# A change to a kernel

A Trainium2 kernel in raw Bass. Each change is traced through the code before it is run; then its result is given, and at the end why.

## The inputs

From the reference program:

~~~python
kernel_name = 'mk_macaron_d1_jaxref_r8_2dbc9f'
~~~

The reference program's inputs, by name, type and shape:

~~~text
L0_attn_q: float32 [2, 512, 512]
L0_attn_w_qkv: float32 [6144, 512]
L0_attn_w_dense: float32 [512, 4096]
L0_ffn_gate_w: float32 [16, 512]
L0_ffn_w_gate_up: float32 [16, 256, 512]
L0_ffn_w_down: float32 [16, 512, 128]
L0_ffn_shared_w_gate_up: float32 [1024, 512]
L0_ffn_shared_w_down: float32 [512, 512]
~~~

## The kernel

This version passes the check below. Parts that the changes do not touch are left out, as marked.

~~~python
from contextlib import ExitStack
from collections import namedtuple
import concourse.bass as bass
from concourse import mybir
F32 = mybir.dt.float32
F32R = mybir.dt.float32r
U32 = mybir.dt.uint32
I32 = mybir.dt.int32
ALU = mybir.AluOpType
ACT = mybir.ActivationFunctionType
AX_X = mybir.AxisListType.X
P = 128
BATCH, SEQ, HID = 2, 512, 512
TOK = BATCH * SEQ
TT = TOK // P
HC = HID // P
NEXP, INTER = 16, 128
NSH = 4
HALF = TT // BATCH
SLOTS = NSH * BATCH
BEFORE = 6
TILES = (2 * TOK + NEXP * (P - 1)) // P
WORDS = TILES // 4 + 1
LOADED_HALF = NEXP // 2 * 16
EARLY = (1, 8)
RING = 4
GU = HC * 2 * INTER
FRONT = 2 * INTER
FW = GU + HID
KV, G, D = 8, 4, 128
ST = SEQ // P
SCORE_SCALE = float(D) ** -0.5
MASKED = -1.0e30
EPS = 1e-5
TRI = [P * i * (i + 1) // 2 for i in range(ST + 1)]
COL = [0, 512, 896, 1152]
PARTS = ((0, 0), (0, 1), (1, 0))
def build(nc, x_in, ffn_w, gate_w, wq, wkv, wd, out):
    keep = ExitStack()
    with keep:
        def sb(name, shape, dt, stack=keep):
            return stack.enter_context(nc.sbuf_tensor(name, shape, dt))
        def pair(name, shape, stack=keep):
            return [sb(f"{name}_hi", shape, F32R, stack), sb(f"{name}_lo", shape, F32R, stack)]
        def sem(name):
            return keep.enter_context(nc.semaphore(name))
        def sems(prefix, names):
            return namedtuple("Sems", names)(*[sem(f"{prefix}_{n}") for n in names.split()])
        bank = [keep.enter_context(nc.psum_tensor(f"bank{i}", [P, 512], F32)) for i in range(8)]
        x = sb("x", [P, TT, HID], F32)
        xnT = pair("xnT", [P, HC, TOK])
# ... lines 52 to 64 left out
        earlier = sb("earlier", [P, NEXP, NEXP], F32)
# ... lines 66 to 138 left out
        x_rows = nc.dram_tensor("x_rows", [TILES * P, HID], F32).ap()
        y_rows = nc.dram_tensor("y_rows", [TILES * P, HID], F32).ap()
        loaded = sems("loaded", "x0 x1 x2 x3 gate q kv d")
        consts = sems("consts", "mem ident below earlier counts zero causal0 causal")
        NORMS = 3
        norm = [sems(f"norm{n}", "var root mul transposed hi lo") for n in range(NORMS)]
# ... lines 145 to 148 left out
        ffn = [sems(f"ffn{n}", "gu_hi gu_lo dn_hi dn_lo g_mm u_mm silu mul act_hi act_lo d_mm added")
               for n in range(2)]
# ... lines 151 to 156 left out
        att = sems("att", "w_hi w_lo proj_mm proj_hi proj_out s_mm masked exp inv normed t_mm t_hi t_lo "
                          "pv_mm pv_hi pv_lo o_mm added")
        stored = sem("stored")
        def wait(eng, s, value):
            if isinstance(value, int) and value <= 0:
                return
            eng.wait_ge(s, value)
        block = keep.enter_context(nc.Block())
        def norm_bank(n, t):
            if n == 1:
                return t if t < HALF else 2 * (t % 2)
            return 4 + t % 4
        def copies(n, k, count):
            return 16 * (n * len(range(k, TILES, RING)) + count)
        def places(eng, it, loads=False):
            word = eng.value_load(tile_w[0:1, bass.ds(it, 1)], min_val=0, max_val=NEXP ** (RING + 2) - 1)
            at = [(word >> 4 * k & NEXP - 1) * FW for k in range(RING + 2)]
            if not loads:
                return at, None
            return at, [((word >> 4 * k + 3 & 1) + 1) * LOADED_HALF for k in range(RING + 2)]
        def tile_steps(eng, step, loads=False):
            at, there = places(eng, 0, loads)
            for k in range(4):
                step(0, k, at, there)
            with eng.Fori(1, TILES // 4) as it:
                at, there = places(eng, it, loads)
                for k in range(4):
                    step(it, k, at, there)
            at, there = places(eng, TILES // 4, loads)
            for k in range(TILES % 4 + 1):
                step(TILES // 4, k, at, there)
        def exists(s, first, last):
            return first <= s <= last if isinstance(s, int) else True
        def att_slots(eng, slot):
            for k in range(8):
                slot(0, k)
            with eng.Fori(1, KV - 1) as g:
                for k in range(8):
                    slot(g, k)
            for k in range(8 + 1):
                slot(KV - 1, k)
        def att_tail(slot):
            for k in range(8 + 1, 8 + 5):
                slot(KV - 1, k)
        def o_bank(u):
            return bank[(0, 1, 3, 2)[u - UNITS - 1] if isinstance(u, int) and u > UNITS else 2]
        UNITS = KV * BATCH * G
        PROJ_AHEAD = 4
        QPOS = (0, 1, 3, 5)
        def qpos(u, r, among=QPOS):
            return r if isinstance(u, int) and u >= UNITS - G else among[r]
        XPOS = (None, 2, 4, 6)
        def first_cuts(cut, first=0, last=2 + G):
            flat = "p c d -> p (c d)"
            for n, (w, raw) in enumerate([(wks, raw_kv[:, 0]), (wvs, raw_kv[:, 1])]
                                         + [(wqs[r], raw_q[:, r]) for r in range(G)]):
                if first <= n < last:
                    cut(w[0][:].rearrange(flat), w[1][:].rearrange(flat), raw.rearrange(flat), n + 1)
# ... lines 215 to 230 left out
        def _(sp):
            xv = x_in.rearrange("(t p) h -> p t h", p=P)
            def load_x(pair_at):
                s = (loaded.x0, loaded.x1, loaded.x2, loaded.x3)[pair_at]
                part = slice(2 * pair_at, 2 * pair_at + 2)
                sp.dma_start(x[:, part, :], xv[:, part, :]).then_inc(s, 16)
            def load_shared(n, e):
                f = ffn[n]
                if e >= 2:
                    sp.wait_ge(f.dn_hi, e - 1)
                    sp.wait_ge(f.dn_lo, e - 1)
                sp.dma_start(raw_w[e % 2][:], ffn_w[NEXP + e]).then_inc(raw_loaded[e % 2], 16)
            def load_tile(n, it, k):
                j = 4 * it + k
                wait(sp, moe[n].x_mm, j - RING + 1)
                sp.dma_start(xn[:, k, :], x_rows[bass.ds(j * P, P), :]).then_inc(tile_in[k], 16)
            def store_tile(n, it, k):
                j = 4 * it + k
                sp.wait_ge(moe[n].y_out, j + 1)
                sp.dma_start(y_rows[bass.ds(j * P, P), :], xn[:, RING + k, :]).then_inc(tile_out[k], 16)
            def feed_forward(n):
                if n == 1:
                    sp.wait_ge(att.pv_mm, UNITS)
                if n == 0:
                    load_x(0)
                    load_x(1)
                load_shared(n, 0)
                if n == 0:
                    load_x(2)
                    load_x(3)
                    sp.dma_start(gw_raw[:], gate_w).then_inc(loaded.gate, 16)
                load_shared(n, 1)
                if n == 1:
                    sp.wait_ge(att.o_mm, UNITS)
                if n == 0:
                    sp.wait_ge(consts.zero, 1)
                    sp.dma_start(x_rows.rearrange("(j p) h -> p j h", p=P),
                                 experts[:, (NEXP - 1) * FW:(NEXP - 1) * FW + HID].unsqueeze(1).to_broadcast([P, TILES, HID])
                                 ).then_inc(route[n].cleared, 16)
                def load_expert(e):
                    sp.dma_start(experts[:, e * FW:(e + 1) * FW], ffn_w[e]).then_inc(moe[n].weights, 16)
                for e in range(NEXP // 2):
                    if n == 0 and e == 4:
                        load_shared(n, 2)
                    load_expert(e)
                if n == 1:
                    load_shared(n, 2)
                sp.wait_ge(moe[n].weights, LOADED_HALF)
                if n == 0:
                    sp.wait_ge(route[n].cleared, 16)
                for e in range(NEXP // 2, NEXP // 2 + EARLY[n]):
                    load_expert(e)
                load_shared(n, 3)
                sp.wait_ge(route[n].scattered, 2 * TT * 16)
                for k in range(4):
                    load_tile(n, 0, k)
                left = range(NEXP // 2 + EARLY[n], NEXP)
                for e in left[:1]:
                    load_expert(e)
                load_tile(n, 1, 0)
                for e in left[1:3]:
                    load_expert(e)
                load_tile(n, 1, 1)
                for e in left[3:]:
                    load_expert(e)
                for k in range(4):
                    store_tile(n, 0, k)
                    if k < 2:
                        load_tile(n, 1, k + 2)
                with sp.Fori(2, TILES // 4) as it:
                    for k in range(4):
                        load_tile(n, it, k)
                        store_tile(n, it - 1, k)
                last = TILES // 4
                for k in range(4):
                    if k < TILES % 4:
                        load_tile(n, last, k)
                    store_tile(n, last - 1, k)
                for k in range(TILES % 4):
                    store_tile(n, last, k)
# ... lines 311 to 325 left out
            for t in range(TT):
                sp.wait_ge(moe[1].added, 4 * (t // 2) + 3 + t % 2)
                sp.wait_ge(ffn[1].added, HALF * (SLOTS - 2) + t + 1)
                sp.dma_start(out[t * P:(t + 1) * P, :], x[:, t, :]).then_inc(stored, 16)
            sp.wait_ge(stored, TT * 16)
        @block.gpsimd
        def _(pool):
# ... lines 333 to 338 left out
            pool.wait_ge(consts.mem, 5)
            nc.gpsimd.affine_select(out=ident[:], in_=ident[:], compare_op=ALU.not_equal, fill=1.0, base=0,
                                    pattern=[[-1, P]], channel_multiplier=1).then_inc(consts.ident, 1)
            nc.gpsimd.affine_select(out=below[:], in_=below[:], compare_op=ALU.is_gt, fill=0.0, base=0,
                                    pattern=[[1, P]], channel_multiplier=-1).then_inc(consts.below, 1)
            nc.gpsimd.affine_select(out=earlier[:], in_=earlier[:], compare_op=ALU.is_gt, fill=0.0, base=0,
                                    pattern=[[1, NEXP], [-1, NEXP]], channel_multiplier=0).then_inc(consts.earlier, 1)
            nc.gpsimd.tensor_copy(counts[:], counts_i[:]).then_inc(consts.counts, 1)
            def low_gu(n, e):
                pool.wait_ge(ffn[n].gu_hi, e + 1)
                nc.gpsimd.tensor_tensor(wgu[1][:].rearrange("p c k i -> p (c k i)"), raw_w[e % 2][:, 0:GU],
                                        wgu[0][:].bitcast(F32).rearrange("p c k i -> p (c k i)"),
                                        ALU.subtract).then_inc(ffn[n].gu_lo, 1)
            def low_dn(n, e):
                pool.wait_ge(ffn[n].dn_hi, e + 1)
                nc.gpsimd.tensor_tensor(wdn[1][:], raw_w[e % 2][:, GU:FW], wdn[0][:].bitcast(F32),
                                        ALU.subtract).then_inc(ffn[n].dn_lo, 1)
            def routed(n):
                base = n * TILES
                def back(par, at, count):
                    pool.wait_ge(tile_part.back_hi, base + count)
                    nc.gpsimd.tensor_tensor(tback[par][1][:], experts[:, bass.ds(at + FRONT, GU - FRONT)],
                                            tback[par][0][:].bitcast(F32),
                                            ALU.subtract).then_inc(tile_part.back_lo, 1)
                def step(it, k, at, there):
                    j, par = 4 * it + k, k % 2
                    if exists(j, 0, TILES - 2):
                        back(1 - par, at[k + 2], j + 2)
                low_gu(n, NSH - 1)
                back(0, places(pool, 0)[0][1], 1)
                low_dn(n, NSH - 1)
                tile_steps(pool, step)
            def feed_forward(n):
                low_gu(n, 0)
                pool.wait_ge(route[n].rows, 1)
                if n == 0:
                    pool.wait_ge(route[n].cleared, 16)
                for t in range(TT):
                    for m in range(2):
                        nc.gpsimd.indirect_dma_start(
                            out=x_rows, out_offset=bass.IndirectOffsetOnAxis(ap=rows[:, t, m:m + 1], axis=0),
                            in_=xn[:, t, :], in_offset=None).then_inc(route[n].scattered, 16)
                routed(n)
                for k in range(RING):
                    pool.wait_ge(tile_out[k], copies(n + 1, k, 0))
                pool.wait_ge(moe[n].y_mm, TILES)
                for t in range(TT):
                    for m in range(2):
                        nc.gpsimd.indirect_dma_start(
                            out=yg[:, t, m, :], out_offset=None, in_=y_rows,
                            in_offset=bass.IndirectOffsetOnAxis(ap=rows[:, t, m:m + 1], axis=0)
                        ).then_inc(gathered[t], 16)
            def slot(g, k):
                u = 8 * g + k
                r = k % 4
                if exists(u, 0, UNITS - 1):
                    for i in (3, 2, 0, 1):
                        if i == 3:
                            wait(pool, att.inv, u + 1)
                        s = sp_[k % 2][:, TRI[i]:TRI[i + 1]]
                        nc.gpsimd.tensor_tensor(s, s, pinv[k % 2][:, i:i + 1].to_broadcast([P, P * (i + 1)]),
                                                ALU.mult).then_inc(att.normed, 1)
                cuts(g, k, low_part)
            def low_part(hi, lo, raw, count):
                wait(pool, att.w_hi, count)
                nc.gpsimd.tensor_tensor(lo, raw, hi.bitcast(F32), ALU.subtract).then_inc(att.w_lo, 1)
            feed_forward(0)
            pool.wait_ge(moe[0].y_mm, TILES)
# ... lines 407 to 414 left out
        def _(act):
            def roots(n, h):
                act.wait_ge(norm[n].var, h + 1)
                part = slice(HALF * h, HALF * h + HALF)
                nc.scalar.activation(root[:, part], rvar[:, part], ACT.Sqrt).then_inc(norm[n].root, 1)
            def turned_norm(n, h):
                for t in range(HALF * h, HALF * h + HALF):
                    act.wait_ge(norm[n].transposed, t + 1)
                    nc.scalar.activation(xnT[0][:, :, t * P:(t + 1) * P],
                                         bank[norm_bank(n, t)][:].rearrange("p (c t) -> p c t", c=HC),
                                         ACT.Copy).then_inc(norm[n].hi, 1)
            def router(n):
                for b in range(BATCH):
                    act.wait_ge(route[n].logits, b + 1)
                    nc.scalar.activation(logT[b], bank[1 + 2 * b][0:NEXP, :],
                                         ACT.Copy).then_inc(route[n].out, 1)
                act.wait_ge(route[n].sub, 1)
                nc.scalar.activation(lexp[:], lsub[:], ACT.Exp).then_inc(route[n].exp, 1)
            def cut_gu(n, e):
                f = ffn[n]
                act.wait_ge(raw_loaded[e % 2], 16 * (n * NSH // 2 + e // 2 + 1))
                wait(act, f.u_mm, 2 * e)
                nc.scalar.activation(wgu[0][:].rearrange("p c k i -> p (c k i)"), raw_w[e % 2][:, 0:GU],
                                     ACT.Copy).then_inc(f.gu_hi, 1)
            def cut_dn(n, e):
                f = ffn[n]
                wait(act, f.d_mm, 4 * 2 * e)
                nc.scalar.activation(wdn[0][:], raw_w[e % 2][:, GU:FW], ACT.Copy).then_inc(f.dn_hi, 1)
            def shared(n, first, last):
                f = ffn[n]
                for s in range(first, last):
                    par = s % 2
                    act.wait_ge(f.g_mm, s + 1)
                    wait(act, f.act_lo, s - 1)
                    if s == 1:
                        act.wait_ge(route[n].turned, 1)
                    nc.scalar.activation(sg[par][:], bank[par][:], ACT.Silu).then_inc(f.silu, 1)
                    if s % 2 and s // 2 + 1 < NSH:
                        cut_gu(n, s // 2 + 1)
                    act.wait_ge(f.mul, s + 1)
                    wait(act, f.d_mm, 4 * (s - 1))
                    nc.scalar.activation(ab[par][0][:], sg[par][:], ACT.Copy).then_inc(f.act_hi, 1)
                    if s % 2 == 0 and s and s != BEFORE:
                        cut_dn(n, s // 2)
            def routed(n):
                m = moe[n]
                base = n * TILES
                def turned(par, count):
                    act.wait_ge(m.x_mm, count)
                    nc.scalar.activation(xT[par][0][:].rearrange("p c t -> p (c t)"), bank[2 + par][:],
                                         ACT.Copy).then_inc(m.x_out, 1)
                def front(at):
                    nc.scalar.activation(tfront[0][:], experts[:, bass.ds(at, FRONT)],
                                         ACT.Copy).then_inc(tile_part.front_hi, 1)
                def back(par, at, there):
                    act.wait_ge(m.weights, there)
                    nc.scalar.activation(tback[par][0][:], experts[:, bass.ds(at + FRONT, GU - FRONT)],
                                         ACT.Copy).then_inc(tile_part.back_hi, 1)
# ... lines 473 to 490 left out
                back(0, at[1], there[1])
                act.wait_ge(ffn[n].dn_lo, NSH - 1)
                front(at[1])
                turned(0, 1)
                cut_dn(n, BEFORE // 2)
                tile_steps(act, step, loads=True)
            def attention():
                def high_part(hi, lo, raw, count):
                    nc.scalar.activation(hi, raw, ACT.Copy).then_inc(att.w_hi, 1)
                def high_parts(g, k):
                    u = 8 * g + k
                    if k == 3 and exists(u, 0, UNITS - 9):
                        act.wait_ge(loaded.kv, 16 * (g + 2))
                        act.wait_ge(att.proj_mm, PROJ_AHEAD + 7 * (2 * g) + XPOS[2] + 1)
                    if 4 <= k <= 7 and exists(u, 0, UNITS - 9):
                        act.wait_ge(loaded.q, 16 * (g + 2))
                        act.wait_ge(att.proj_mm, PROJ_AHEAD + 7 * (2 * g + (k - 1) // 4) + QPOS[(k - 1) % 4] + 1)
                    if k == 4:
                        act.wait_ge(loaded.d, 16 * (g + 1))
                        wait(act, att.o_mm, u - 4)
                    cuts(g, k, high_part)
                def turned_hi(u, n, lo_col, hi_col, b):
                    act.wait_ge(att.t_mm, 3 * u + n + 1)
                    if n == 0:
                        wait(act, att.pv_mm, u)
                    if n == 2:
                        nc.scalar.activation(pT_last[:], bank[b][:, hi_col - lo_col:hi_col - lo_col + P], ACT.Copy)
                    nc.scalar.activation(pT[0][:, lo_col:hi_col], bank[b][:, 0:hi_col - lo_col],
                                         ACT.Copy).then_inc(att.t_hi, 1)
                def query(src):
                    nc.scalar.activation(q_first[:], src[:, 0:P], ACT.Copy)
                    nc.scalar.activation(qT[0][:, P:], src[:, P:], ACT.Copy).then_inc(att.proj_hi, 1)
                def key(b):
                    nc.scalar.activation(k_first[b][:], bank[0][:, 0:P], ACT.Copy)
                    nc.scalar.activation(kT[b][0][:], bank[0][:], ACT.Copy).then_inc(att.proj_hi, 1)
                def value(b):
                    nc.scalar.activation(v_last[b][:], bank[0][:, 3 * P:], ACT.Copy)
                    nc.scalar.activation(vv[b][0][:, 0:3, :].rearrange("p c d -> p (c d)"), bank[0][:, 0:3 * P],
                                         ACT.Copy).then_inc(att.proj_hi, 1)
# ... lines 530 to 577 left out
            def feed_forward(n):
                roots(2 * n, 0)
                if n == 1:
                    act.wait_ge(att.o_mm, UNITS)
                cut_gu(n, 0)
                turned_norm(2 * n, 0)
                if n == 0:
                    act.wait_ge(loaded.gate, 16)
                    nc.scalar.activation(gw[0][:], gw_raw[:], ACT.Copy).then_inc(route[n].gate_hi, 1)
                roots(2 * n, 1)
                cut_dn(n, 0)
                turned_norm(2 * n, 1)
                shared(n, 0, 1)
                router(n)
                shared(n, 1, BEFORE)
                routed(n)
                shared(n, BEFORE, SLOTS)
# ... lines 595 to 598 left out
        def _(dve):
            def statistics(n, h):
# ... lines 601 to 603 left out
                def then(ins):
                    count[0] += 1
                    ins.then_inc(norm_chain, 1)
                    dve.wait_ge(norm_chain, count[0])
                if n == 1:
                    dve.wait_ge(moe[0].added, 2 * HALF * (h + 1))
                if n == 2:
                    dve.wait_ge(att.added, UNITS - HALF * (1 - h))
                for t in range(HALF * h, HALF * h + HALF):
                    if n == 0 and t % 2 == 0:
# ... lines 614 to 624 left out
            def scaled(n, h, then):
                s = norm[n]
                part = slice(HALF * h, HALF * h + HALF)
                dve.wait_ge(s.root, h + 1)
                then(nc.vector.tensor_tensor(newt[:, part], root[:, part], root[:, part], ALU.mult))
                then(nc.vector.tensor_tensor(newt[:, part], newt[:, part], veps[:, part], ALU.mult))
                then(nc.vector.tensor_scalar(newt[:, part], newt[:, part], -0.5, 1.5, ALU.mult, ALU.add))
                then(nc.vector.tensor_tensor(rstd[:, part], newt[:, part], root[:, part], ALU.mult))
                for t in range(HALF * h, HALF * h + HALF):
                    nc.vector.tensor_scalar(xn[:, t, :], x[:, t, :], mv[:, t, 0:1], rstd[:, t:t + 1], ALU.subtract,
                                            ALU.mult).then_inc(s.mul, 1)
            def normalise(n, h):
                scaled(n, h, statistics(n, h))
            def turned_norm(n, h):
                s = norm[n]
                for t in range(HALF * h, HALF * h + HALF):
                    dve.wait_ge(s.hi, t + 1)
                    nc.vector.tensor_tensor(xnT[1][:, :, t * P:(t + 1) * P],
                                            bank[norm_bank(n, t)][:].rearrange("p (c t) -> p c t", c=HC),
                                            xnT[0][:, :, t * P:(t + 1) * P].bitcast(F32),
                                            ALU.subtract).then_inc(s.lo, 1)
            def router(n):
                s = route[n]
                count = [0]
                def then(ins):
                    count[0] += 1
                    ins.then_inc(s.chain, 1)
                    dve.wait_ge(s.chain, count[0])
                logits = bank[7][:, 0:TT * NEXP].rearrange("p (t e) -> p t e", e=NEXP)
                dve.wait_ge(s.turned, 1)
                then(nc.vector.tensor_reduce(lmax[:], logits, AX_X, ALU.max))
                nc.vector.tensor_tensor(lsub[:], logits, lmax[:].unsqueeze(2).to_broadcast([P, TT, NEXP]),
                                        ALU.subtract).then_inc(s.sub, 1)
                dve.wait_ge(s.exp, 1)
                then(nc.vector.tensor_reduce(lsum[:], lexp[:], AX_X, ALU.add))
                then(nc.vector.reciprocal(lrec[:], lsum[:]))
                then(nc.vector.tensor_tensor(prob[:], lexp[:], lrec[:].unsqueeze(2).to_broadcast([P, TT, NEXP]),
                                             ALU.mult))
                for t in range(TT):
                    last = nc.vector.max(top8[:, t, :], prob[:, t, :])
                then(last)
                for t in range(TT):
                    last = nc.vector.max_index(idx8[:, t, :], top8[:, t, :], prob[:, t, :])
                then(last)
                then(nc.vector.tensor_copy(idxf[:], idx8[:]))
                then(nc.vector.tensor_tensor(tsum[:], top8[:, :, 0], top8[:, :, 1], ALU.add))
                then(nc.vector.reciprocal(trec[:], tsum[:]))
                then(nc.vector.tensor_scalar(trec[:], trec[:], 0.5, None, ALU.mult))
                then(nc.vector.tensor_tensor(wtop[:], top8[:, :, 0:2], trec[:].unsqueeze(2).to_broadcast([P, TT, 2]),
                                             ALU.mult))
                dve.wait_ge(consts.counts, 1)
                for m in range(2):
                    then(nc.vector.tensor_tensor(hot[:, m], counts[:, 0:NEXP].unsqueeze(1).to_broadcast([P, TT, NEXP]),
                                                 idxf[:, :, m:m + 1].to_broadcast([P, TT, NEXP]), ALU.is_equal))
                nc.vector.tensor_tensor(chosen[:], hot[:, 0], hot[:, 1], ALU.add).then_inc(s.chosen, 1)
                return then
            def place(n, then):
# ... lines 682 to 709 left out
                nc.vector.tensor_copy(tile_w[:], wordf[:]).then_inc(s.rows, 1)
            def low_gu(n, e):
                dve.wait_ge(ffn[n].gu_hi, e + 1)
                nc.vector.tensor_tensor(wgu[1][:].rearrange("p c k i -> p (c k i)"), raw_w[e % 2][:, 0:GU],
                                        wgu[0][:].bitcast(F32).rearrange("p c k i -> p (c k i)"),
                                        ALU.subtract).then_inc(ffn[n].gu_lo, 1)
            def low_dn(n, e):
                dve.wait_ge(ffn[n].dn_hi, e + 1)
                nc.vector.tensor_tensor(wdn[1][:], raw_w[e % 2][:, GU:FW], wdn[0][:].bitcast(F32),
                                        ALU.subtract).then_inc(ffn[n].dn_lo, 1)
            def add_down(n, s):
                f = ffn[n]
                for t in range(HALF):
                    tile = HALF * (s % 2) + t
                    dve.wait_ge(f.d_mm, HALF * s + t + 1)
                    wait(dve, f.added, HALF * (s - 2) + t + 1)
                    if s == SLOTS - 2 and t < 2:
                        dve.wait_ge(moe[n].added, 3 + t)
                    nc.vector.scalar_tensor_tensor(out=x[:, tile, :], in0=bank[4 + t][:], scalar=0.5,
                                                   in1=x[:, tile, :], op0=ALU.mult, op1=ALU.add).then_inc(f.added, 1)
            def shared(n, first, last):
                f = ffn[n]
                for s in range(first, last):
                    par = s % 2
                    dve.wait_ge(f.silu, s + 1)
                    dve.wait_ge(f.u_mm, s + 1)
                    nc.vector.tensor_tensor(sg[par][:], sg[par][:], bank[2 + par][:], ALU.mult).then_inc(f.mul, 1)
                    if s % 2 and s // 2 + 1 < NSH and s != BEFORE - 1:
                        low_gu(n, s // 2 + 1)
                    dve.wait_ge(f.act_hi, s + 1)
                    nc.vector.tensor_tensor(ab[par][1][:], sg[par][:], ab[par][0][:].bitcast(F32),
                                            ALU.subtract).then_inc(f.act_lo, 1)
                    if s and s != BEFORE:
                        add_down(n, s - 1)
                    if s % 2 == 0 and s and s != BEFORE:
                        low_dn(n, s // 2)
# ... lines 746 to 748 left out
                def turned(par, count):
                    dve.wait_ge(m.x_out, count)
                    nc.vector.tensor_tensor(xT[par][1][:].rearrange("p c t -> p (c t)"), bank[2 + par][:],
                                            xT[par][0][:].bitcast(F32).rearrange("p c t -> p (c t)"),
                                            ALU.subtract).then_inc(tile_part.x_lo, 1)
                def front(at, count):
                    dve.wait_ge(tile_part.front_hi, base + count)
                    nc.vector.tensor_tensor(tfront[1][:], experts[:, bass.ds(at, FRONT)],
                                            tfront[0][:].bitcast(F32), ALU.subtract).then_inc(tile_part.front_lo, 1)
# ... lines 758 to 777 left out
            def combine(n, t):
                for m in range(2):
                    for tile in (t, t + 1):
                        if m == 0:
                            dve.wait_ge(gathered[tile], 2 * 16 * (n + 1))
                            dve.wait_ge(ffn[n].added, HALF * (SLOTS - 4) + tile + 1 if t == 0 else
                                        HALF * (SLOTS - 2) + tile + 1)
                        wait(dve, moe[n].added, 2 * t + 2 * m - 1 + tile - t)
                        nc.vector.scalar_tensor_tensor(out=x[:, tile, :], in0=yg[:, tile, m, :],
                                                       scalar=wtop[:, tile, m:m + 1], in1=x[:, tile, :],
                                                       op0=ALU.mult, op1=ALU.add).then_inc(moe[n].added, 1)
            def attention():
                def turned_lo(u, n, lo_col, hi_col, b):
                    dve.wait_ge(att.t_hi, 3 * u + n + 1)
                    nc.vector.tensor_tensor(pT[1][:, lo_col:hi_col], bank[b][:, 0:hi_col - lo_col],
                                            pT[0][:, lo_col:hi_col].bitcast(F32), ALU.subtract).then_inc(att.t_lo, 1)
                def low(dst, src, hi, s):
                    nc.vector.tensor_tensor(dst, src, hi.bitcast(F32), ALU.subtract).then_inc(s, 1)
                after_statistics = []
                def slot(g, k):
                    u, par, r, b = 8 * g + k, k % 2, k % 4, (k // 4) % 2
                    quad = 2 * g + k // 4
                    if exists(u, 0, UNITS - 1):
                        for n, (i, bk, c) in enumerate(((3, 3, 0), (2, 4, 0), (0, 4, 384), (1, 5, 0))):
                            if n != 2:
                                dve.wait_ge(att.s_mm, 3 * u + (0, 1, 1, 2)[n] + 1)
# ... lines 804 to 808 left out
                    if exists(u, 1, UNITS):
                        turned_lo(u - 1, 0, COL[0], COL[1], 6)
                        turned_lo(u - 1, 1, COL[1], COL[2], 7)
                    if isinstance(u, int) and u == 1:
                        scaled(1, 1, after_statistics[0])
                    if exists(u, 0, UNITS - 1):
# ... lines 815 to 821 left out
                    if exists(u, 5, UNITS + 4):
                        tile = (3, 4, 5, 6, 7, 0, 1, 2)[k % 8]
                        dve.wait_ge(att.o_mm, u - 4)
                        nc.vector.tensor_tensor(x[:, tile, :], o_bank(u)[:], x[:, tile, :], ALU.add).then_inc(att.added, 1)
                    if exists(u, 1, UNITS):
                        ru, bu = (k - 1) % 4, ((k - 1) // 4) % 2
                        dve.wait_ge(att.pv_hi, u)
                        low(oT[bu][ru][1][:], bank[1][:], oT[bu][ru][0][:], att.pv_lo)
                    if isinstance(u, int) and u == 0:
                        after_statistics.append(statistics(1, 1))
                    if isinstance(u, int) and u == 1:
                        turned_norm(1, 1)
                    if exists(u, 0, UNITS - 5):
                        if r == 1:
                            dve.wait_ge(att.proj_hi, 3 + 6 * quad + 2 + 1)
                            low(kT[1 - b][1][:], bank[0][:], kT[1 - b][0][:], att.proj_out)
                        if r == 2:
                            dve.wait_ge(att.proj_mm, PROJ_AHEAD + 7 * quad + XPOS[2] + 1)
                            nc.vector.tensor_copy(vT[:], bank[0][:]).then_inc(att.proj_out, 1)
                        if r == 3:
                            dve.wait_ge(att.proj_hi, 3 + 6 * quad + 5 + 1)
                            low(vv[1 - b][1][:, 0:3, :].rearrange("p c d -> p (c d)"), bank[0][:, 0:3 * P],
                                vv[1 - b][0][:, 0:3, :].rearrange("p c d -> p (c d)"), att.proj_out)
                dve.wait_ge(consts.causal, 1)
                dve.wait_ge(att.proj_hi, 1)
                low(kT[0][1][:], bank[0][:], kT[0][0][:], att.proj_out)
                dve.wait_ge(att.proj_mm, 2)
                nc.vector.tensor_copy(vT[:], bank[3][:]).then_inc(att.proj_out, 1)
                dve.wait_ge(att.proj_hi, 2)
                low(qT[1][:, P:], bank[4][:, P:], qT[0][:, P:], att.proj_out)
                dve.wait_ge(att.proj_hi, 3)
                low(vv[0][1][:, 0:3, :].rearrange("p c d -> p (c d)"), bank[0][:, 0:3 * P],
                    vv[0][0][:, 0:3, :].rearrange("p c d -> p (c d)"), att.proj_out)
                att_slots(dve, slot)
                normalise(2, 0)
                att_tail(slot)
            def feed_forward(n):
                if n == 0:
                    normalise(2 * n, 0)
                turned_norm(2 * n, 0)
                if n == 0:
                    dve.wait_ge(route[n].gate_hi, 1)
                    nc.vector.tensor_tensor(gw[1][:], gw_raw[:], gw[0][:].bitcast(F32),
                                            ALU.subtract).then_inc(route[n].gate_lo, 1)
                normalise(2 * n, 1)
                turned_norm(2 * n, 1)
                low_dn(n, 0)
                shared(n, 0, 1)
                then = router(n)
                shared(n, 1, 2)
                place(n, then)
                shared(n, 2, BEFORE)
                routed(n)
                shared(n, BEFORE, SLOTS - 1)
                combine(n, 0)
                shared(n, SLOTS - 1, SLOTS)
                combine(n, 2)
            feed_forward(0)
            normalise(1, 0)
            turned_norm(1, 0)
            add_down(0, SLOTS - 1)
            combine(0, 4)
            combine(0, 6)
            attention()
            feed_forward(1)
            add_down(1, SLOTS - 1)
            combine(1, 4)
            combine(1, 6)
        @block.tensor
        def _(pe):
            def turn_norm(n, h):
                if n == 0:
                    pe.wait_ge(consts.ident, 1)
                for t in range(HALF * h, HALF * h + HALF):
                    pe.wait_ge(norm[n].mul, t + 1)
                    wait(pe, norm[n].lo, t - 1 if n == 1 and h == 1 else t - 3)
                    for c in range(HC):
                        last = nc.tensor.transpose(bank[norm_bank(n, t)][:, c * P:(c + 1) * P], xn[:, t, c * P:(c + 1) * P],
                                                   ident[:])
                    last.then_inc(norm[n].transposed, 1)
            def router(n):
                if n == 0:
                    pe.wait_ge(route[n].gate_lo, 1)
                for b in range(BATCH):
                    pe.wait_ge(norm[2 * n].lo, HALF * (b + 1))
                    m = 0
                    for c in range(HC):
                        for a, z in PARTS:
                            last = nc.tensor.matmul(bank[1 + 2 * b][0:NEXP, :], gw[a][:, c, :],
                                                    xnT[z][:, c, b * SEQ:(b + 1) * SEQ],
                                                    start=(m == 0), stop=(m == 3 * HC - 1))
                            m += 1
                    last.then_inc(route[n].logits, 1)
                for t in range(TT):
                    if t % HALF == 0:
                        pe.wait_ge(route[n].out, t // HALF + 1)
                    last = nc.tensor.transpose(bank[7][:, t * NEXP:(t + 1) * NEXP], logT[t // HALF][:, t % HALF * P:(t % HALF + 1) * P],
                                               ident[0:NEXP, 0:NEXP])
                last.then_inc(route[n].turned, 1)
            def gate_up(n, s):
                f, tb, par = ffn[n], s % 2, s % 2
                pe.wait_ge(f.gu_lo, s // 2 + 1)
                pe.wait_ge(norm[2 * n].lo, HALF * (tb + 1))
                wait(pe, f.mul, s - 1)
                for half, done in ((0, f.g_mm), (1, f.u_mm)):
                    if half == 1 and s == 3:
                        pe.wait_ge(route[n].rows, 1)
                    m = 0
                    for c in range(HC):
                        for a, b in PARTS:
                            last = nc.tensor.matmul(bank[2 * half + par][:], wgu[a][:, c, half, :],
                                                    xnT[b][:, c, tb * SEQ:(tb + 1) * SEQ],
                                                    start=(m == 0), stop=(m == 3 * HC - 1))
                            m += 1
                    last.then_inc(done, 1)
            def down(n, s):
                f = ffn[n]
                pe.wait_ge(f.dn_lo, s // 2 + 1)
                pe.wait_ge(f.act_lo, s + 1)
                for t in range(HALF):
                    wait(pe, f.added, HALF * (s - 1) + t + 1)
                    if s == 0 and t == 3:
                        pe.wait_ge(route[n].sub, 1)
                    for m, (a, b) in enumerate(PARTS):
                        last = nc.tensor.matmul(bank[4 + t][:], ab[s % 2][a][:, t * P:(t + 1) * P],
                                                wdn[b][:], start=(m == 0), stop=(m == 2))
                    last.then_inc(f.d_mm, 1)
            def rank(n):
                pe.wait_ge(route[n].chosen, 1)
                pe.wait_ge(consts.earlier, 1)
                pe.wait_ge(ffn[n].mul, 2)
                flat = chosen[:].rearrange("p t e -> p (t e)")
                nc.tensor.matmul(bank[3][:, 0:TT * NEXP], below[:], flat, start=True, stop=False,
                                 skip_group_check=True)
                for t in range(TT):
                    last = nc.tensor.matmul(bank[3][:, (t + 1) * NEXP:(TT + 1) * NEXP], ones[:],
                                            chosen[:, t, :].unsqueeze(1).to_broadcast([P, TT - t, NEXP]),
                                            start=False, stop=(t == TT - 1), skip_group_check=True)
                last.then_inc(route[n].ranked, 1)
            def turn(n, k, it, par, count):
                pe.wait_ge(tile_in[k], copies(n, k, it + 1))
                wait(pe, tile_part.x_lo, n * TILES + count - 2)
                for c in range(HC):
                    last = nc.tensor.transpose(bank[2 + par][:, c * P:(c + 1) * P], xn[:, k, c * P:(c + 1) * P],
                                               ident[:])
                last.then_inc(moe[n].x_mm, 1)
            def routed(n):
                m = moe[n]
                base = n * TILES
                def step(it, k, at, there):
# ... lines 972 to 974 left out
                    if exists(j, 1, TILES):
                        pe.wait_ge(m.mul, j)
                        if isinstance(j, int) and j == 1:
                            pe.wait_ge(ffn[n].added, HALF * BEFORE)
                        wait(pe, m.h_out, j - 1)
                        nc.tensor.transpose(bank[4 + 1 - par][:, 0:P], ht[:], ident[:]).then_inc(m.h_mm, 1)
                    if exists(j, 0, TILES - 1):
                        pe.wait_ge(tile_part.x_lo, base + j + 1)
                        pe.wait_ge(tile_part.front_lo, base + j + 1)
                        wait(pe, m.mul, j - 1)
                        i = 0
                        for c in range(HC):
                            if c == 1:
                                last.then_inc(tile_part.front_mm, 1)
                                pe.wait_ge(tile_part.back_lo, base + j + 1)
                            piece, start = (tfront, 0) if c == 0 else (tback[par], (c - 1) * FRONT)
                            for a, b in PARTS:
                                last = nc.tensor.matmul(bank[par][:, 0:2 * INTER], xT[par][a][:, c, :],
                                                        piece[b][:, start:start + FRONT],
# ... lines 994 to 1003 left out
            def attention():
                def project(w, b, before, into=bank[0]):
                    wait(pe, att.proj_out, before)
                    m = 0
                    for c in range(HC):
                        for a, z in PARTS:
                            last = nc.tensor.matmul(into[:], w[a][:, c, :], xnT[z][:, c, b * SEQ:(b + 1) * SEQ],
                                                    start=(m == 0), stop=(m == 3 * HC - 1))
                            m += 1
                    last.then_inc(att.proj_mm, 1)
                def turn_value(before):
                    wait(pe, att.proj_out, before)
                    for j in range(ST):
                        last = nc.tensor.transpose(bank[0][:, j * P:(j + 1) * P], vT[:, j * P:(j + 1) * P], ident[:])
                    last.then_inc(att.proj_mm, 1)
                def turn(par, j, b, at):
                    for i in range(j, ST):
                        last = nc.tensor.transpose(bank[b][:, at + (i - j) * P:at + (i - j + 1) * P],
                                                   sp_[par][:, TRI[i] + j * P:TRI[i] + (j + 1) * P], ident[:])
                    return last
                def slot(g, k):
# ... lines 1025 to 1027 left out
                    if exists(u, 0, UNITS - 1):
                        if isinstance(u, int) and u == 0:
                            pe.wait_ge(att.proj_out, PROJ_AHEAD - 1)
                        else:
                            pe.wait_ge(att.proj_out, before - 1 if r == 0 else before + qpos(u, r - 1) + 1)
                        for n, (bk, tiles) in enumerate(((3, ((3, 0),)), (4, ((2, 0), (0, 384))), (5, ((1, 0),)))):
                            wait(pe, att.masked, 4 * (u - 1) + (1, 3, 4)[n])
# ... lines 1035 to 1058 left out
                    if exists(u, 5, UNITS + 4):
                        ob = (0, 1, 1, 1, 1, 0, 0, 0)[k % 8]
                        tile = (r - 1) % 4
                        if r == 1:
                            pe.wait_ge(att.pv_lo, u - 1)
                        wait(pe, att.added, UNITS - HALF if isinstance(u, int) and u > UNITS else u - 5)
                        m = 0
                        for h in range(G):
                            if k == 5:
                                pe.wait_ge(att.w_lo, 6 + 10 * g + (3 if exists(u, 0, UNITS - 9) else 1) + h)
                            for a, z in PARTS:
                                last = nc.tensor.matmul(o_bank(u)[:], oT[ob][h][a][:, tile * P:(tile + 1) * P],
                                                        wds[h][z][:], start=(m == 0), stop=(m == 3 * G - 1))
                                m += 1
                        last.then_inc(att.o_mm, 1)
                    if exists(u, 1, UNITS):
                        bu = ((k - 1) // 4) % 2
                        wait(pe, att.pv_lo, u - 1)
                        for j in range(ST):
                            if j != 3:
                                pe.wait_ge(att.t_lo, 3 * (u - 1) + j + 1)
                            if j == ST - 1:
                                last = nc.tensor.matmul(bank[1][:, j * P:SEQ], v_last[bu][:], pT_last[:],
                                                        start=False, stop=True, skip_group_check=True)
                                continue
                            for m, (a, z) in enumerate(PARTS):
                                last = nc.tensor.matmul(bank[1][:, j * P:SEQ], vv[bu][a][:, j, :],
                                                        pT[z][:, COL[j]:COL[j] + SEQ - j * P],
                                                        start=(j == 0 and m == 0), stop=False,
                                                        skip_group_check=True)
                        last.then_inc(att.pv_mm, 1)
                    if isinstance(u, int) and u == 1:
                        pe.wait_ge(att.proj_out, before + QPOS[1] + 1)
                        turn_norm(1, 1)
                        pe.wait_ge(norm[1].lo, TT)
                    if r and exists(u, 0, UNITS - 5):
                        at = before + XPOS[r]
                        if r == 1:
                            if k == 5:
                                pe.wait_ge(att.w_lo, 6 + 10 * g + 2)
                            project(wks, 1 - b, at)
                        if r == 2:
                            project(wvs, 1 - b, at)
                        if r == 3:
                            turn_value(at)
                pe.wait_ge(norm[1].lo, HALF)
                pe.wait_ge(att.w_lo, 1)
                project(wks, 0, 0)
                pe.wait_ge(att.w_lo, 2)
                project(wvs, 0, 0, bank[3])
                pe.wait_ge(att.w_lo, 3)
                pe.wait_ge(ffn[0].added, HALF * SLOTS)
                project(wqs[0], 0, 0, bank[4])
                turn_value(2)
                att_slots(pe, slot)
                att_tail(slot)
            def keep_busy(count):
                for _ in range(count):
                    nc.tensor.transpose(bank[0][:, 0:P], ident[:], ident[:])
            def feed_forward(n):
                if n == 0:
                    pe.wait_ge(consts.ident, 1)
                    keep_busy(36)
                turn_norm(2 * n, 0)
                if n == 0:
                    keep_busy(8)
                gate_up(n, 0)
                turn_norm(2 * n, 1)
                router(n)
                gate_up(n, 1)
                down(n, 0)
                rank(n)
                for s in range(2, BEFORE):
                    gate_up(n, s)
                    down(n, s - 1)
                turn(n, 0, 0, 0, 1)
                down(n, BEFORE - 1)
                routed(n)
                for s in range(BEFORE, SLOTS):
                    gate_up(n, s)
                    if s == BEFORE + 1:
                        pe.wait_ge(moe[n].y_out, TILES)
                    if s > BEFORE:
                        down(n, s - 1)
                down(n, SLOTS - 1)
            feed_forward(0)
            turn_norm(1, 0)
            attention()
            feed_forward(1)
def _layout(np, q, w_qkv, w_dense, gate, w_gate_up, w_down, sh_gate_up, sh_down):
    gu = w_gate_up.reshape(NEXP, 2, INTER, HC, P).transpose(0, 4, 3, 1, 2).reshape(NEXP, P, GU)
    sgu = sh_gate_up.reshape(2, NSH, INTER, HC, P).transpose(1, 4, 3, 0, 2).reshape(NSH, P, GU)
    dn = w_down.transpose(0, 2, 1)
    sdn = sh_down.reshape(HID, NSH, INTER).transpose(1, 2, 0)
    ffn_w = np.concatenate([np.concatenate([gu, dn], 2), np.concatenate([sgu, sdn], 2)], 0)
    gate_w = gate.reshape(NEXP, HC, P).transpose(2, 1, 0)
    nq = KV * G * D
    wq = w_qkv[:nq].reshape(KV, G, D, HC, P).transpose(0, 4, 1, 3, 2)
    wkv = w_qkv[nq:].reshape(2, KV, D, HC, P).transpose(1, 4, 0, 3, 2)
    wd = w_dense.reshape(HID, KV, G, D).transpose(1, 3, 2, 0)
    return dict(x=q.reshape(TOK, HID), ffn_w=ffn_w, gate_w=gate_w, wq=wq, wkv=wkv, wd=wd)
def kernel(**inputs):
# ... lines 1161 to 1168 left out
    for name, v in laid.items():
        arrays[f"in_{name}"] = np.ascontiguousarray(v)
        args.append(nc.dram_tensor(f"in_{name}", v.shape, mybir.dt.from_np(v.dtype), kind="ExternalInput").ap())
    out = nc.dram_tensor("out_x", (TOK, HID), F32, kind="ExternalOutput").ap()
    build(nc, *args, out)
    r = run_bass_kernel_spmd(nc, [arrays], core_ids=[0])
    return r.results[0]["out_x"].reshape(BATCH, SEQ, HID)
~~~

## The check

Each version is built for the chip and then run in the instruction-level simulator with its race detector on. The run must end, and the outputs must be finite and agree with the reference within bounds. A version can fail by a data race, a semaphore race, a deadlock, NaN or inf, wrong values, a read of memory that it has not written, or a refusal by the build. The simulator fills memory that was never written with NaN and refuses most reads of bytes that still belong to an earlier tile.

## Change 1, to the kernel above

~~~diff
--- before.py
+++ after.py
@@ -369,7 +369,8 @@
                 low_dn(n, NSH - 1)
                 tile_steps(pool, step)
             def feed_forward(n):
-                low_gu(n, 0)
+                if n == 1:
+                    low_gu(n, 0)
                 pool.wait_ge(route[n].rows, 1)
                 if n == 0:
                     pool.wait_ge(route[n].cleared, 16)
@@ -860,10 +861,12 @@
                     normalise(2 * n, 0)
                 turned_norm(2 * n, 0)
                 if n == 0:
+                    low_gu(n, 0)
+                normalise(2 * n, 1)
+                if n == 0:
                     dve.wait_ge(route[n].gate_hi, 1)
                     nc.vector.tensor_tensor(gw[1][:], gw_raw[:], gw[0][:].bitcast(F32),
                                             ALU.subtract).then_inc(route[n].gate_lo, 1)
-                normalise(2 * n, 1)
                 turned_norm(2 * n, 1)
                 low_dn(n, 0)
                 shared(n, 0, 1)
@@ -918,6 +921,24 @@
                     last = nc.tensor.transpose(bank[7][:, t * NEXP:(t + 1) * NEXP], logT[t // HALF][:, t % HALF * P:(t % HALF + 1) * P],
                                                ident[0:NEXP, 0:NEXP])
                 last.then_inc(route[n].turned, 1)
+            def first_gate_up(n):
+                f = ffn[n]
+                for m, (a, b) in enumerate(PARTS):
+                    if m == 0:
+                        pe.wait_ge(f.gu_hi, 1)
+                        pe.wait_ge(norm[2 * n].hi, HALF)
+                    elif m == 1:
+                        pe.wait_ge(norm[2 * n].lo, HALF)
+                    else:
+                        pe.wait_ge(f.gu_lo, 1)
+                    for half, done in ((0, f.g_mm), (1, f.u_mm)):
+                        if n == 1 and m == 0:
+                            pe.wait_ge(att.added, UNITS - 3 + 3 * half)
+                        for c in range(HC):
+                            last = nc.tensor.matmul(bank[2 * half][:], wgu[a][:, c, half, :], xnT[b][:, c, 0:SEQ],
+                                                    start=(m == 0 and c == 0), stop=(m == 2 and c == HC - 1))
+                        if m == 2:
+                            last.then_inc(done, 1)
             def gate_up(n, s):
                 f, tb, par = ffn[n], s % 2, s % 2
                 pe.wait_ge(f.gu_lo, s // 2 + 1)
@@ -1122,7 +1143,7 @@
                 turn_norm(2 * n, 0)
                 if n == 0:
                     keep_busy(8)
-                gate_up(n, 0)
+                first_gate_up(n)
                 turn_norm(2 * n, 1)
                 router(n)
                 gate_up(n, 1)
~~~

### Trace

1. Hunks in order.
- Pool `feed_forward`: `low_gu(n, 0)` now runs only for n == 1. Touches `wgu[1]`, `raw_w[0]`, `ffn[n].gu_hi`, `ffn[n].gu_lo`.
- DVE `feed_forward`: adds `low_gu(0, 0)` after `turned_norm(0, 0)`, and moves `normalise(2 * n, 1)` ahead of the gate's low part. Touches `wgu[1]`, `xn[:, 4:8]`, `gw[1]`, `gu_lo`, `gate_hi`, `gate_lo`, `norm[0].root`, `norm[0].mul`.
- PE: new `first_gate_up(n)`. Writes `bank[0]` and `bank[2]`, reads `wgu[a]` and `xnT[b][:, c, 0:512]`. Waits on `gu_hi`, `gu_lo`, `norm.hi`, `norm.lo`, `att.added`. Increments `g_mm`, `u_mm`.
- PE `feed_forward`: `gate_up(n, 0)` becomes `first_gate_up(n)`.

2. Constants: TT = 8, HALF = 4, HC = 4, UNITS = 64, SLOTS = 8, BEFORE = 6. The bodies of `statistics`, the attention slots and the tails of the SP, Pool and ACT programs are partly left out; nothing is assumed of them.

3. Does `ffn[0].gu_lo` keep its count and order? Increments for n = 0 are now: e = 0 on DVE (new), e = 1 and 2 on DVE (`shared`, s = 1, 3; s = 5 is excluded by `s != BEFORE - 1`), e = 3 on Pool in `routed`. The total is still 4. Each waits `gu_hi >= e + 1`. `cut_gu(n, e)` waits `u_mm >= 2e`, and `u_mm` reaches 1 only after the m == 2 matmuls, which wait `gu_lo >= 1`. So the second increment cannot come before the wait for 1 is met. The DVE `low_gu` already exists, with SBUF operands that all start at partition 0.

4. What leaves Pool with the removed call? For n = 0 it loses `pool.wait_ge(gu_hi, 1)`. The next lines are `wait_ge(route[0].rows, 1)` and `cleared >= 16`. `rows` comes from DVE `place`, after `shared(0, 0, 1)`, which waited on `u_mm >= 1`. That is later than `gu_hi >= 1`, so nothing is lost.

5. Can the new DVE order deadlock for n = 0?
ACT order: `roots(0,0)`, `cut_gu(0,0)`, `turned_norm(0,0)`, gate copy, `roots(0,1)`, `cut_dn`, `turned_norm(0,1)`.
DVE order: `normalise(0,0)`, `turned_norm(0,0)`, `low_gu`, `normalise(0,1)`, gate low part, `turned_norm(0,1)`.
`low_gu` needs `gu_hi >= 1` from `cut_gu(0,0)`, which waits only `raw_loaded[0] >= 16`. `scaled(0,1)` needs `root >= 2`. ACT's `roots(0,1)` needs `var >= 2` from DVE statistics, and sits behind the gate copy, which needs only `loaded.gate >= 16`. The gate low part needs `gate_hi >= 1`, raised before `roots(0,1)`. PE `first_gate_up(0)` needs `hi >= 4`, `lo >= 4` and `gu_lo >= 1`, none of which depends on `turn_norm(0,1)`. No cycle appears.

6. Who guards `gw[1]` and `raw_w[0]`? PE `router(0)` waits `gate_lo >= 1` before reading `gw`. `load_shared(0, 2)` overwrites `raw_w[0]` after `dn_hi >= 1` and `dn_lo >= 1`. The read of `raw_w[0][:, 0:GU]` is now on DVE, ahead of `low_dn(0,0)`, which raises `dn_lo`. Is completion ordered, beyond queue order? `low_dn` follows DVE `turned_norm(0,1)`, which waits `hi >= 5..8`. These follow PE `turn_norm(0,1)`, issued after `pe.wait_ge(f.gu_lo, 1)`. A semaphore chain orders the read before the reload.

7. Are the operands of each part ready? PARTS gives:
- m = 0: `wgu[0]`, `xnT[0]`, behind `gu_hi >= 1` and `hi >= 4`. `hi` counts tiles 0 to 3, which are columns 0:512.
- m = 1: `wgu[0]`, `xnT[1]`, behind `lo >= 4`.
- m = 2: `wgu[1]`, `xnT[0]`, behind `gu_lo >= 1`.
For n = 1 `gu_lo` comes from Pool's kept call. DVE reads `xnT[0]` and `wgu[0]` at the same time as m = 0, which is read against read in SBUF.

8. Do the interleaved groups spoil each other? The order is bank0 c0..3, bank2 c0..3, repeated for m = 0, 1, 2. Each bank gets 12 matmuls, `start` on the first and `stop` on the last. The Trainium skill, "PSUM — Partial Sum Buffer", states that a first matmul clears the written-bits of its own bank only, and warns about two open groups in one bank and quadrant. Here the groups are in banks 0 and 2. `g_mm` rises on bank0's last matmul and `u_mm` on bank2's last, one each as before. Only the summation order changes.

9. Bank conflicts for n = 0. `keep_busy(8)` writes `bank[0][:, 0:128]` just before, on PE. The Trainium skill, "TensorE: Matmul & The Clock Gate", states that matmuls start and end in program order; the `start=True` matmul then overwrites all 512 columns. DVE's `turned_norm(0,0)` reads `norm_bank(0, t)` = banks 4 to 7 during m = 0, so it is disjoint from banks 0 and 2.

10. Bank conflicts for n = 1: m = 0 now starts behind `norm[2].hi >= 4`, not `lo >= 4`. What did `lo >= 4` cover? DVE runs `normalise(2,0)`, `att_tail` (k = 9..12, u = 65..68), then `turned_norm(2,0)`. In the tail `o_bank(u)` is bank 0, 1, 3, 2 for u = 65, 66, 67, 68. The add at u is increment number u − 4 of `att.added`: u = 65 gives 61, u = 68 gives 64. The new wait is `UNITS - 3 + 3 * half`: 61 for bank0, 64 for bank2. Both match the last add that reads the bank. The adds at u ≤ 64 read bank2 and are counted within 64.

11. Other earlier readers of bank0 and bank2. Projection copies out of bank0 stop at u = 59 (`UNITS - 5`). The printed DVE reads precede the add at u = 65 on DVE, and `proj_out` waits at later slots cover them. ACT's copies raise `proj_hi`, which DVE waits on. PE's own o matmul at u = 65 already wrote bank0, and the 61st add follows it through `o_mm >= 61`.

12. Can `att.added >= 64` be met? The tail adds need `o_mm >= 61..64`, issued by PE in `att_tail` before `feed_forward(1)`. DVE reaches them after `scaled(2,0)`, which needs `roots(2,0)`, the first line of ACT's `feed_forward(1)`. `statistics(2,0)` waits `added >= 60`, met at u = 64. `att.added` has one incrementing engine in the printed lines, so 61 and 64 are unambiguous.

13. Later PE work formerly behind `gate_up(n,0)`: `turn_norm(2n,1)` overwrites banks 4 to 7 behind `lo >= t - 3`, and all waits of the old call (`gu_lo >= 1`, `lo >= 4`) still precede it. For n = 1 the DVE order is unchanged, since the gate block is skipped.

14. Weighing. No fault was followed to a failure. The riskiest new access is the early write to `bank[0]` and `bank[2]` for n = 1, closed by `pe.wait_ge(att.added, UNITS - 3 + 3 * half)`. The remaining doubt lies in the left-out attention and statistics lines. The forecast is a pass.

Verdict before the run: it passes the check (chance of passing: 85 in 100).

### Result

The version passed the check. It also gave the right result on a Trainium2 chip.

## Why change 1 passed

A near version failed with a data race:

~~~text
PsumBankConflict: PSUM bank conflict (core 0): PE WRITE(bank0) and the earlier DVE READ(bank0) both use PSUM bank 0, partitions 0-31, and nothing orders them: the earlier instruction is DVE instruction #1548 and engine PE is only synchronized with DVE instructions through #1547.
Prior Instruction I-4764 : DVE TensorTensor wait:S[att_o_mm]>=61 out=[dt.float32@x_set+2048:[[4096, 128], [1, 512]]] in=[dt.float32@bank0_set:[[512, 128], [1, 512]], dt.float32@x_set+2048:[[4096, 128], [1, 512]]] op=AluOpType.add  update:S[att_added]++1
[cut]
~~~

From that version to this one:

~~~diff
--- before.py
+++ after.py
@@ -933,4 +933,6 @@
                         pe.wait_ge(f.gu_lo, 1)
                     for half, done in ((0, f.g_mm), (1, f.u_mm)):
+                        if n == 1 and m == 0:
+                            pe.wait_ge(att.added, UNITS - 3 + 3 * half)
                         for c in range(HC):
                             last = nc.tensor.matmul(bank[2 * half][:], wgu[a][:, c, half, :], xnT[b][:, c, 0:SEQ],
~~~

The weak place is the second feed-forward. The old `gate_up(1, 0)` wrote `bank[0]` and `bank[2]` only after `norm[2].lo >= HALF`, which DVE raises after `att_tail`, so the tail adds were covered. `first_gate_up` starts its `m == 0` matmuls behind `norm[2].hi`, an ACT count. That links PE to DVE only through `scaled(2, 0)`, which stands before the tail.

In the tail `o_bank(u)` is bank 0, 1, 3, 2 for u = 65 to 68, and the add at u is increment u − 4 of `att.added`. `pe.wait_ge(att.added, UNITS - 3 + 3 * half)` waits for 61 before bank 0 and 64 before bank 2.

The near version lacks this line. Its message names I-4764, a DVE add that waits `att_o_mm >= 61`, reads bank0 and updates `att_added`: the add at u = 65. PE is synchronized only through DVE #1547, the instruction before it. The PE write is cut from the message; the two versions differ only in this wait, and the first write to bank 0 behind it is the first matmul of `first_gate_up(1)`.

The rule is in the message and in the Trainium skill, "PSUM — Partial Sum Buffer": two engines on one bank and quadrant must be ordered; if their accesses fall at the same time, the chip raises a collision error and colliding readers mostly get wrong data. A version with the wait for 61 alone is not shown.

The trace in hindsight. Step 10 decided it: it asked what `lo >= 4` had covered and matched 61 and 64 to the last adds that read banks 0 and 2. The near version's message confirms the count of 61. Two claims say too much. Step 11's "stop at u = 59" is shown only for the key and value copies: the branch of `qpos` for `u >= UNITS - G` points to query projections after that, in left-out lines, and their bank is not printed. Step 2's "nothing is assumed of them" did not hold. Step 11 rested partly on left-out lines of the attention slots for "`proj_out` waits at later slots cover them", and step 5 on the left-out part of `statistics` for the `var` count. The passing run settles both doubts, and the one left open in step 14, for this program.

To carry over. When a matmul group is started earlier by waiting on another engine's count (`hi` in place of `lo`), list what the old wait also ordered, above all the last reads of the destination PSUM banks. Check that each such bank has a wait that covers its last reader, such as one whose value equals the count at that reader.
